# A change to a kernel

A Trainium2 kernel in raw Bass. Each change is traced through the code before it is run; then its result is given, and at the end why.

## The inputs

The reference program's inputs, by name, type and shape:

~~~text
L0_attn_a_x: float32 [4, 1024, 128]
L0_attn_a_w_qkv: float32 [384, 128]
L0_attn_a_w_fc: float32 [128, 128]
L0_attn_a_b_fc: float32 [128]
L0_attn_a_gamma: float32 [128]
L0_attn_a_beta: float32 [128]
L0_attn_b_Wq: float32 [128, 1024]
L0_attn_b_Wk: float32 [128, 512]
L0_attn_b_Wv: float32 [128, 512]
L0_attn_b_Wo: float32 [1024, 128]
L0_ffn_gate_w: float32 [128, 8]
L0_ffn_w1: float32 [8, 128, 512]
L0_ffn_w2: float32 [8, 512, 128]
~~~

## The kernel

This version passes the check below. Parts that the changes do not touch are left out, as marked.

~~~python
import concourse.bass as bass
from concourse import mybir
from contextlib import ExitStack
F32 = mybir.dt.float32
F16 = mybir.dt.float16
BF16 = mybir.dt.bfloat16
U32 = mybir.dt.uint32
ALU = mybir.AluOpType
ACT = mybir.ActivationFunctionType
AX_X = mybir.AxisListType.X
P = 128
B, S = 4, 1024
T = S // P
NT = B * T
NH, NKV = 8, 4
GROUP = NH // NKV
E = 8
FC = 4
CAP = 2 * S // E
CH = CAP // P
ROWS = E * B
SCALE = float(P) ** -0.5
EPS = 1e-5
ONE = 8
WS = 64.0
class Steps:
    def __init__(self, sem):
        self.sem, self.base, self.n, self.outer = sem, ONE, 0, []
    @property
    def at(self):
        return self.base + self.n
# ... lines 32 to 35 left out
    def expect(self, n=1):
        self.n += n
        return self.at
    def enter(self, i, per):
        self.outer.append((self.base, self.n, per))
        self.base, self.n = self.base + self.n + i * per, 0
# ... lines 42 to 45 left out
def flat(ap):
    return ap.rearrange("p a b -> p (a b)")
class Net:
    def __init__(self, nc, ctx):
        self.nc, self.ctx = nc, ctx
        self.n = 0
    def sb(self, ctx, name, shape, dt=F32):
        self.n += 1
        return ctx.enter_context(self.nc.sbuf_tensor(f"{name}_{self.n}", shape, dt))
    def ps(self, ctx, name, shape, dt=F32):
        self.n += 1
        return ctx.enter_context(self.nc.psum_tensor(f"{name}_{self.n}", shape, dt))
    def sem(self, ctx, name):
        self.n += 1
        return ctx.enter_context(self.nc.semaphore(f"{name}_{self.n}"))
    def makers(self, ctx):
        self.stage_sems = []
        def sem(name, swdge=False):
            if swdge:
                return self.sem(ctx, name)
            self.stage_sems.append(self.sem(ctx, name))
            return self.stage_sems[-1]
        return (lambda *a: self.sb(ctx, *a)), (lambda *a: self.ps(ctx, *a)), sem
    def raise_sems(self):
        with self.nc.Block() as block:
            @block.sync
            def _(sp):
                for s in self.stage_sems:
                    sp.sem_inc(s, ONE)
def load_stage(net, d, first):
    nc, ctx = net.nc, net.ctx
    net.x = net.sb(ctx, "x", [P, NT, P])
    net.stats = net.sb(ctx, "x_stats", [P, NT, 6])
# ... lines 79 to 83 left out
    net.w = {k: net.sb(ctx, k, [P, n], types.get(k, F32)) for k, n in plain.items()}
    parts = {"w1": E * FC * P, "w2": E * FC * P, "wq": NH * P, "wk": NKV * P, "wv": NKV * P}
    net.hi = {k: net.sb(ctx, k + "_hi", [P, n], F16) for k, n in parts.items()}
    net.lo = {k: net.sb(ctx, k + "_lo", [P, n], F16) for k, n in parts.items()}
    net.w.update({k: net.sb(first, k, [P, n]) for k, n in early.items()})
    net.raw = {k: net.sb(first, k + "_raw", [P, n]) for k, n in parts.items()}
    net.s_raw = {k: net.sem(first, k + "_loaded") for k in parts}
    s_rest = net.sem(first, "rest_loaded")
    s_x = [net.sem(first, f"x_loaded{b}") for b in range(B)]
    with nc.Block() as block:
        @block.sync
        def _(sp):
            x_tiles = d["x"].rearrange("(t p) c -> p t c", p=P)
            n = 0
            for b in range(B):
                sp.dma_start(net.x[:, b * T:(b + 1) * T, :], x_tiles[:, b * T:(b + 1) * T, :]).then_inc(s_x[b], 16)
            for k in (*early, *plain):
                sp.dma_start(net.w[k][:], d[k]).then_inc(s_rest, 16)
                n += 16
            for k in parts:
                sp.dma_start(net.raw[k][:], d[k]).then_inc(net.s_raw[k], 16)
            sp.wait_ge(s_rest, n)
        @block.vector
        def _(dve):
            for b in range(B):
                dve.wait_ge(s_x[b], 16)
                tile_stats(net, b, range(T))
def norm_var(nc, dve, done, sem_var, stats, work, mean):
    me, mo, ve, vo = stats[:, :, 1], stats[:, :, 4], stats[:, :, 2], stats[:, :, 5]
    total, diff, var, sq = work[:, 0, :], work[:, 1, :], work[:, 2, :], work[:, 3, :]
    done.step(nc.vector.tensor_tensor(total, me, mo, ALU.add))
    done.step(nc.vector.tensor_tensor(diff, me, mo, ALU.subtract))
    done.step(nc.vector.tensor_tensor(var, ve, vo, ALU.add))
    dve.wait_ge(done.sem, done.at)
    done.step(nc.vector.tensor_scalar(mean, total, 0.5, None, op0=ALU.mult))
    done.step(nc.vector.tensor_tensor(sq, diff, diff, ALU.mult))
    dve.wait_ge(done.sem, done.at)
    done.step(nc.vector.tensor_scalar(sq, sq, 0.25, EPS, op0=ALU.mult, op1=ALU.add))
    dve.wait_ge(done.sem, done.at)
    sem_var.step(nc.vector.scalar_tensor_tensor(var, var, 1.0 / P, sq, ALU.mult, ALU.add))
def norm_stats(nc, dve, done, sem_var, sem_std, stats, work, mean, rstd):
    norm_var(nc, dve, done, sem_var, stats, work, mean)
# ... lines 126 to 133 left out
def attention_a(net):
    nc, w = net.nc, net.w
    with ExitStack() as ctx:
        sb, ps, sem = net.makers(ctx)
# ... lines 138 to 154 left out
        psC = ps("psC", [P, 512])
        s_var, s_std = sem("var"), sem("std")
        s_dve, s_pool = sem("dve"), sem("pool")
        chunks = [(k, slice(c, min(c + S, raw.shape[1]))) for k, raw in net.raw.items() for c in range(0, raw.shape[1], S)]
        s_high, s_scaled, s_pool_scaled = sem("weights_high"), sem("weights_scaled"), sem("pool_scaled")
# ... lines 160 to 162 left out
        s_xsum, s_v, s_vb, s_c = sem("xsum"), sem("v"), sem("v_b"), sem("c")
        s_s, s_nb, s_exp, s_hn, s_hvar, s_hstd = sem("scores"), sem("nbias"), sem("exp"), sem("hn"), sem("hvar"), sem("hstd")
        net.raise_sems()
        with nc.Block() as block:
            @block.tensor
            def _(pe):
                pe.matmul(psC[:, 0:P], w["wq_a"][:], w["wk_a"][:], start=True, stop=True).then_inc(s_g, 1)
                def turn(b):
                    pe.wait_ge(s_xs, ONE + (b + 1) * T)
                    if b:
                        pe.wait_ge(s_qglo, ONE + b)
                    for t in range(T):
                        last = pe.transpose(psT[:, t * P:(t + 1) * P], xs[b % 2][:, t, :], w["ident"][:])
                    last.then_inc(s_xT, 1)
                def through_wv(b):
                    pe.wait_ge(s_xsum, ONE + b + 1)
                    pe.matmul(psC[:, P:P + 1], w["wv_aT"][:], xsum[:], start=True, stop=True).then_inc(s_v, 1)
                def through_wfc(b):
                    pe.wait_ge(s_vb, ONE + b + 1)
                    pe.matmul(psC[:, 2 * P:3 * P], vsum_b[:], w["wfc_T"][:], start=True, stop=True).then_inc(s_c, 1)
                def queries(b):
                    pe.wait_ge(s_xlo, ONE + b + 1)
                    if b == 0:
                        pe.wait_ge(s_glo, ONE + 1)
                    hi, lo = xT_hi[b % 2], xT_lo[b % 2]
                    for c in range(2):
                        cols = slice(c * 512, (c + 1) * 512)
                        for i, (l, r) in enumerate(((g_hi, hi), (g_hi, lo), (g_lo, hi))):
                            last = pe.matmul(psT[:, cols], l[:], r[:, cols], start=(i == 0), stop=(i == 2))
                    last.then_inc(s_qg, 1)
                def scores(b, t):
                    if t == 0:
                        pe.wait_ge(s_qglo, ONE + b + 1)
                    if b * T + t >= 2:
                        pe.wait_ge(s_exp, ONE + b * T + t - 1)
                    r = b % 2
                    for c in range(2):
                        cols = slice(c * 512, (c + 1) * 512)
                        for i, (l, k) in enumerate(((qg_hi, xT_hi), (qg_hi, xT_lo), (qg_lo, xT_hi))):
                            last = pe.matmul(psS[t % 2][:, cols], l[r][:, t * P:(t + 1) * P], k[r][:, cols],
                                             start=(i == 0), stop=(i == 2))
                    last.then_inc(s_s, 1)
                ahead = {3: (turn,), 5: (through_wv,), 6: (through_wfc, queries)}
                for step in (turn, through_wv, through_wfc, queries):
                    step(0)
                for b in range(B):
                    for t in range(T):
                        scores(b, t)
                        if b + 1 < B:
                            for step in ahead.get(t, ()):
                                step(b + 1)
            @block.vector
            def _(dve):
                done, var, std = Steps(s_dve), Steps(s_var), Steps(s_std)
                hvar, hstd = Steps(s_hvar), Steps(s_hstd)
                def settle():
                    dve.wait_ge(done.sem, done.at)
# ... lines 220 to 254 left out
                def add_rows(b):
                    dve.wait_ge(s_exp, ONE + (b + 1) * T)
                    done.step(nc.vector.reciprocal(rinv[:], rowsum[:, b % 2]))
                    settle()
# ... lines 259 to 270 left out
                def rows_var(b):
                    norm_var(nc, dve, done, hvar, hstats, hwork, hmean[:])
# ... lines 273 to 285 left out
                nc.vector.scalar_tensor_tensor(g_lo[:], psC[:, 0:P], WS, g_hi[:], ALU.mult, ALU.subtract).then_inc(s_glo, 1)
                norm_stats(nc, dve, done, var, std, net.stats, work, mean[:], rstd[:])
                for step in (norm_x, sum_x, xT_low, spread_v, take_c, queries_low):
                    step(0)
# ... lines 290 to 310 left out
                tile_stats(net, B - 1, range(T))
            @block.scalar
            def _(act):
                act.wait_ge(s_g, ONE + 1)
                nc.scalar.activation(g_hi[:], psC[:, 0:P], ACT.Copy, scale=WS).then_inc(s_ghi, 1)
                act.wait_ge(s_var, ONE + 1)
                nc.scalar.activation(work[:, 2, :], work[:, 2, :], ACT.Sqrt).then_inc(s_std, 1)
                def xT_high(b):
                    act.wait_ge(s_xsum, ONE + b + 1)
                    if b >= 2:
                        act.wait_ge(s_s, ONE + (b - 1) * T)
                    nc.scalar.activation(xT_hi[b % 2][:], psT[:], ACT.Copy).then_inc(s_xhi, 1)
                def queries_high(b):
                    act.wait_ge(s_qg, ONE + b + 1)
                    nc.scalar.activation(qg_hi[b % 2][:], psT[:], ACT.Copy).then_inc(s_qghi, 1)
                def root(b):
                    act.wait_ge(s_hvar, ONE + b + 1)
                    nc.scalar.activation(hwork[:, 2, :], hwork[:, 2, :], ACT.Sqrt).then_inc(s_hstd, 1)
                xT_high(0)
                queries_high(0)
                def weights(n):
                    k, cols = chunks[n]
                    if cols.start == 0:
                        act.wait_ge(net.s_raw[k], 16)
                    raw = net.raw[k][:, cols]
                    nc.scalar.activation(net.hi[k][:, cols], raw, ACT.Copy, scale=WS).then_inc(s_high, 1)
                    if n % 2 == 0:
                        act.wait_ge(s_high, ONE + n + 1)
                        nc.scalar.activation(raw, raw, ACT.Copy, scale=WS).then_inc(s_scaled, 1)
                ahead = {3: (xT_high,), 6: (queries_high,)}
                for b in range(B):
                    for t in range(T):
                        n = b * T + t
                        act.wait_ge(s_nb, ONE + n + 1)
                        if n >= 2:
                            act.wait_ge(s_exp, ONE + n - 1)
                        nc.scalar.activation(prob[:, t % 2, :], psS[t % 2][:], ACT.Exp, bias=nbias[:, b % 2, t:t + 1],
                                             scale=SCALE / WS, accum_out=rowsum[:, b % 2, t:t + 1]).then_inc(s_exp, 1)
                        if b and t == 2:
                            root(b - 1)
                        if n < len(chunks):
                            weights(n)
                        if b + 1 < B:
                            for step in ahead.get(t, ()):
                                step(b + 1)
                root(B - 1)
            @block.gpsimd
            def _(pool):
                for n, (k, cols) in enumerate(chunks):
                    if n % 2:
                        pool.wait_ge(s_high, ONE + n + 1)
                        nc.gpsimd.tensor_scalar(net.raw[k][:, cols], net.raw[k][:, cols], WS, None, op0=ALU.mult
                                                ).then_inc(s_pool_scaled, 1)
                        pool.wait_ge(s_pool_scaled, ONE + n // 2 + 1)
                    else:
                        pool.wait_ge(s_scaled, ONE + n // 2 + 1)
                    nc.gpsimd.tensor_tensor(net.lo[k][:, cols], net.raw[k][:, cols], net.hi[k][:, cols], ALU.subtract)
                with pool.Fori(0, B - 1) as b:
                    rows = net.x[:, bass.ds(b * T, T), :]
                    pool.wait_ge(s_hn, ONE + (b + 1) * T)
                    nc.gpsimd.tensor_tensor(hn[:], hn[:], w["gamma"][:, None, :].to_broadcast([P, T, P]), ALU.mult).then_inc(s_pool, 1)
                    pool.wait_ge(s_pool, ONE + b * 3 + 1)
                    nc.gpsimd.tensor_tensor(hn[:], hn[:], w["beta"][:, None, :].to_broadcast([P, T, P]), ALU.add).then_inc(s_pool, 1)
                    pool.wait_ge(s_pool, ONE + b * 3 + 2)
                    nc.gpsimd.tensor_tensor(rows, rows, hn[:], ALU.add).then_inc(s_pool, 1)
def ffn(net, xn_dram, out=None):
    with ExitStack() as ctx:
        idx = net.sb(ctx, "idx", [P, CH, ROWS], U32)
        token = net.sb(ctx, "token", [P, CH, ROWS])
        weight = net.sb(ctx, "weight", [P, CH, ROWS])
        ffn_route(net, xn_dram, idx, token, weight)
        ffn_experts(net, xn_dram, idx, token, weight, out)
def ffn_route(net, xn_dram, idx, token, weight):
    nc, w = net.nc, net.w
    PARTS = 3
    UP = 2.0 ** 15
    COLS = 1 + PARTS
    FINE = 32
    COARSE = CAP // FINE
    QUARTERS = P // FINE
    GROUPS = ROWS // QUARTERS
    BITS = 11
    ROUND = 1.5 * 2.0 ** 23
    LEAST = 2.0 ** -126
    MANTISSA = 23
    with ExitStack() as ctx:
        sb, ps, sem = net.makers(ctx)
        work = sb("work", [P, 4, NT])
        mean, rstd = sb("mean", [P, NT]), sb("rstd", [P, NT])
        xs = [sb(f"xs{i}", [P, T, P]) for i in range(2)]
        xT_hi, xT_lo = ([sb(f"xT_{n}{i}", [P, S], F16) for i in range(2)] for n in ("hi", "lo"))
        gate_hi, gate_lo = sb("gate_hi", [P, E], F16), sb("gate_lo", [P, E], F16)
        logits, prob = sb("logits", [P, NT, E]), sb("prob", [P, NT, E])
        pairs = sb("pairs", [P, T, ROWS])
        top, tot = sb("top", [P, NT]), sb("tot", [P, NT])
        trial, higher, lower, step, passed = (sb(n, [P, ROWS]) for n in ("trial", "higher", "lower", "step", "passed"))
        above, equal, taken = (sb(n, [P, T, ROWS], F16) for n in ("above", "equal", "taken"))
        room, slot, part = sb("room", [P, ROWS]), sb("slot", [P, T, ROWS]), sb("part", [P, T, ROWS])
        whole = sb("whole", [P, T, ROWS])
        coarse, fine = sb("coarse", [P, T, ROWS], F16), sb("fine", [P, T, ROWS], F16)
        cols = sb("cols", [P, B, T * E, COLS], F16)
        is_coarse, is_fine = sb("is_coarse", [P, B, T * E, COARSE], F16), sb("is_fine", [P, B, T * E, FINE], F16)
        moved = sb("moved", [P, B, T * E, COLS, COARSE], F16)
        summed = sb("summed", [P, GROUPS, QUARTERS, COARSE])
        psT = [ps(f"psT{i}", [P, S]) for i in range(2)]
        psL = ps("psL", [P, 512])
        psC = ps("psC", [P, 512])
        psR = ps("psR", [P, 512])
        lists = psT[0][:].rearrange("p (g q k c) -> p g q k c", g=GROUPS, q=QUARTERS, k=COLS)
        s_var, s_std, s_dve = sem("var"), sem("std"), sem("dve")
        s_xs, s_xT, s_xhi, s_xlo, s_lg, s_gate = sem("xs"), sem("xT"), sem("x_hi"), sem("x_lo"), sem("logits"), sem("gate")
        s_xn = [sem(f"xn_dram{i}") for i in range(2)]
        s_sub, s_exp, s_mask, s_count, s_used = sem("sub"), sem("exp"), sem("mask"), sem("count"), sem("count_used")
        s_rank, s_fine, s_moved, s_listed = sem("rank"), sem("is_fine"), sem("moved"), sem("listed")
        s_numbers = sem("numbers_moved")
        s_coarse, s_cols, s_pairs, s_pool = sem("is_coarse"), sem("cols"), sem("pairs"), sem("pool")
        xn_tiles = xn_dram.rearrange("(t p) c -> p t c", p=P)
        COUNTS = 7 + MANTISSA + 2
        def by_sequence(te):
            return te.rearrange("p b (t e) -> p t b e", t=T)
        def rows_of(tr):
            return tr.rearrange("p t (b e) -> p t b e", b=B)
        def move(engine, b, k):
            return engine.tensor_tensor(moved[:, b, :, k, :], is_coarse[:, b],
                                        cols[:, b, :, k][:, :, None].to_broadcast([P, T * E, COARSE]), ALU.mult)
        def over_tiles(rows):
            return rows[:][:, None, :].to_broadcast([P, T, ROWS])
        net.raise_sems()
        with nc.Block() as block:
            @block.sync
            def _(sp):
                for b in range(B):
                    sp.wait_ge(s_xs, ONE + (b + 1) * T)
                    sp.dma_start(xn_tiles[:, b * T:(b + 1) * T, :], xs[b % 2][:]).then_inc(s_xn[b % 2], 16)
                for i in range(2):
                    sp.wait_ge(s_xn[i], ONE + 16 * B // 2)
            @block.tensor
            def _(pe):
                def turn(b):
                    pe.wait_ge(s_xs, ONE + (b + 1) * T)
                    if b >= 2:
                        pe.wait_ge(s_xlo, ONE + b - 1)
                    for t in range(T):
                        last = pe.transpose(psT[b % 2][:, t * P:(t + 1) * P], xs[b % 2][:, t, :], w["ident"][:])
                    last.then_inc(s_xT, 1)
                turn(0)
                for b in range(B):
                    if b + 1 < B:
                        turn(b + 1)
                    pe.wait_ge(s_xlo, ONE + b + 1)
                    if b == 0:
                        pe.wait_ge(s_gate, ONE + 2)
                    for t in range(T):
                        at = (b * T + t) * E
                        for i, (l, r) in enumerate(((xT_hi, gate_hi), (xT_hi, gate_lo), (xT_lo, gate_hi))):
                            last = pe.matmul(psL[:, at:at + E], l[b % 2][:, t * P:(t + 1) * P], r[:],
                                             start=(i == 0), stop=(i == 2))
                    last.then_inc(s_lg, 1)
                def count(mask):
                    for t in range(T):
                        last = pe.matmul(psC[:, 0:ROWS], w["ones"][:], mask[:, t, :], start=(t == 0), stop=(t == T - 1))
                    last.then_inc(s_count, 1)
                def rank(mask):
                    for t in range(T):
                        for i in range(t + 1):
                            last = pe.matmul(psR[:, t * ROWS:(t + 1) * ROWS], w["upto" if i == t else "ones"][:],
                                             mask[:, i, :], start=(i == 0), stop=(i == t))
                    last.then_inc(s_rank, 1)
                with pe.Fori(0, COUNTS // 4) as n:
                    for i in range(4):
                        pe.wait_ge(s_mask, ONE + 4 * n + i + 1)
                        count(above)
                pe.wait_ge(s_mask, ONE + COUNTS + 1)
                rank(equal)
                pe.wait_ge(s_mask, ONE + COUNTS + 2)
                rank(taken)
                with pe.Fori(0, B) as b:
                    pe.wait_ge(s_fine, ONE + b + 1)
                    pe.wait_ge(s_numbers, ONE + b + 1)
                    pe.wait_ge(s_moved, ONE + PARTS * (b + 1))
                    for g in range(E // QUARTERS):
                        for t in range(T):
                            rows = slice(t * E + g * QUARTERS, t * E + (g + 1) * QUARTERS)
                            group = bass.ds(b * (E // QUARTERS) + g, 1)
                            last = pe.matmul(lists[:, group].rearrange("p a q k c -> p (a q k c)"),
                                             is_fine[:, bass.ds(b, 1), rows, :].rearrange("p a r f -> p (a r f)"),
                                             moved[:, bass.ds(b, 1), rows].rearrange("p a r k c -> p (a r k c)"),
                                             start=(t == 0), stop=(t == T - 1))
                    last.then_inc(s_listed, 1)
            @block.gpsimd
            def _(pool):
                pool.wait_ge(s_pairs, ONE + 1)
                nc.gpsimd.tensor_copy(by_sequence(cols[:, :, :, 0]), w["number"][:][:, :, None, None].to_broadcast([P, T, B, E])
                                      ).then_inc(s_cols, 1)
                nc.gpsimd.tensor_scalar(part[:], pairs[:], UP, None, op0=ALU.mult).then_inc(s_pool, 1)
                for k in range(PARTS):
                    pool.wait_ge(s_pool, ONE + 1 + k)
                    nc.gpsimd.tensor_copy(by_sequence(cols[:, :, :, 1 + k]), rows_of(part[:])).then_inc(s_cols, 1)
                    if k < PARTS - 1:
                        pool.wait_ge(s_cols, ONE + 2 + k)
                        nc.gpsimd.tensor_tensor(rows_of(part[:]), rows_of(part[:]), by_sequence(cols[:, :, :, 1 + k]),
                                                ALU.subtract).then_inc(s_pool, 1)
                pool.wait_ge(s_cols, ONE + COLS)
                for b in range(B):
                    pool.wait_ge(s_coarse, ONE + b + 1)
                    for k in range(1, COLS):
                        move(nc.gpsimd, b, k).then_inc(s_moved, 1)
            @block.scalar
            def _(act):
                act.wait_ge(s_var, ONE + 1)
                nc.scalar.activation(work[:, 2, :], work[:, 2, :], ACT.Sqrt).then_inc(s_std, 1)
                for b in range(B):
                    act.wait_ge(s_xT, ONE + b + 1)
                    if b >= 2:
                        act.wait_ge(s_lg, ONE + b - 1)
                    nc.scalar.activation(xT_hi[b % 2][:], psT[b % 2][:], ACT.Copy).then_inc(s_xhi, 1)
                act.wait_ge(s_sub, ONE + 1)
                nc.scalar.activation(prob[:], prob[:], ACT.Exp).then_inc(s_exp, 1)
            @block.vector
            def _(dve):
                done, var, std, mask, used = Steps(s_dve), Steps(s_var), Steps(s_std), Steps(s_mask), Steps(s_used)
                counts = Steps(s_count)
                def settle():
                    dve.wait_ge(done.sem, done.at)
                norm_stats(nc, dve, done, var, std, net.stats, work, mean[:], rstd[:])
                def norm_x(b):
                    if b >= 2:
                        dve.wait_ge(s_xT, ONE + b - 1)
                        dve.wait_ge(s_xn[b % 2], ONE + 16 * (b // 2))
                    for t in range(T):
                        i = b * T + t
                        nc.vector.tensor_scalar(xs[b % 2][:, t, :], net.x[:, i, :], mean[:, i:i + 1], rstd[:, i:i + 1],
                                                op0=ALU.subtract, op1=ALU.mult).then_inc(s_xs, 1)
                def xT_low(b):
                    dve.wait_ge(s_xhi, ONE + b + 1)
                    nc.vector.tensor_tensor(xT_lo[b % 2][:], psT[b % 2][:], xT_hi[b % 2][:], ALU.subtract).then_inc(s_xlo, 1)
                norm_x(0)
                nc.vector.tensor_scalar(gate_hi[:], w["gate"][:], WS, None, op0=ALU.mult).then_inc(s_gate, 1)
                dve.wait_ge(s_gate, ONE + 1)
                nc.vector.scalar_tensor_tensor(gate_lo[:], w["gate"][:], WS, gate_hi[:], ALU.mult,
                                               ALU.subtract).then_inc(s_gate, 1)
                norm_x(1)
                for b in range(B):
                    xT_low(b)
                    if b + 2 < B:
                        norm_x(b + 2)
                dve.wait_ge(s_lg, ONE + B)
                done.step(nc.vector.tensor_scalar(logits[:].rearrange("p n e -> p (n e)"), psL[:, 0:NT * E], 1.0 / WS, None,
                                                  op0=ALU.mult))
                settle()
                done.step(nc.vector.reduce_max(top[:], logits[:], AX_X))
                settle()
                nc.vector.tensor_tensor(prob[:], logits[:], top[:][:, :, None].to_broadcast([P, NT, E]),
                                        ALU.subtract).then_inc(s_sub, 1)
                done.step(nc.vector.memset(trial[:], LEAST * 2.0 ** 64))
                dve.wait_ge(s_exp, ONE + 1)
                done.step(nc.vector.reduce_sum(tot[:], prob[:], AX_X))
                settle()
                done.step(nc.vector.reciprocal(tot[:], tot[:]))
                settle()
                for b in range(B):
                    rows = slice(b * T, (b + 1) * T)
                    done.step(nc.vector.tensor_tensor(pairs[:, :, b * E:(b + 1) * E], prob[:, rows, :],
                                                      tot[:, rows][:, :, None].to_broadcast([P, T, E]), ALU.mult))
                settle()
                dve.sem_inc(s_pairs, 1)
                def probe(up):
                    mask.step(nc.vector.tensor_tensor(above[:], pairs[:], over_tiles(trial), ALU.is_ge))
                    up()
                    settle()
                    dve.wait_ge(s_count, counts.expect())
                    done.step(nc.vector.scalar_tensor_tensor(passed[:], psC[:, 0:ROWS], float(CAP), higher[:],
                                                             ALU.is_ge, ALU.mult))
                    settle()
                    done.step(nc.vector.tensor_tensor(trial[:], lower[:], passed[:], ALU.max))
                    settle()
                for k in reversed(range(7)):
                    def exponent():
                        up, down = (2.0 ** 2 ** (k - 1), 2.0 ** -2 ** (k - 1)) if k else (1.0, 0.5)
                        done.step(nc.vector.tensor_scalar(higher[:], trial[:], up, None, op0=ALU.mult))
                        done.step(nc.vector.tensor_scalar(lower[:], trial[:], down, None, op0=ALU.mult))
                    probe(exponent)
                def mantissa():
                    done.step(nc.vector.tensor_scalar(step[:], step[:], 0.5, None, op0=ALU.mult))
                    settle()
                    done.step(nc.vector.tensor_tensor(higher[:], trial[:], step[:], ALU.add))
                    done.step(nc.vector.tensor_tensor(lower[:], trial[:], step[:], ALU.subtract))
                def last_bit():
                    done.step(nc.vector.tensor_copy(higher[:], trial[:]))
                    done.step(nc.vector.tensor_tensor(lower[:], trial[:], step[:], ALU.subtract))
                done.step(nc.vector.tensor_scalar(step[:], trial[:], 0.5, None, op0=ALU.mult))
                done.step(nc.vector.tensor_scalar(trial[:], trial[:], 1.5, None, op0=ALU.mult))
                settle()
                rounds = (MANTISSA - 1) // BITS
                with dve.Fori(0, rounds) as n:
                    for c, per in ((done, 5 * BITS), (mask, BITS), (counts, BITS)):
                        c.enter(n, per)
                    for i in range(BITS):
                        probe(mantissa)
                    for c in (done, mask, counts):
                        c.leave(rounds)
                probe(last_bit)
                reach = trial
                mask.step(nc.vector.tensor_tensor(above[:], pairs[:], over_tiles(reach), ALU.is_ge))
                dve.wait_ge(s_count, counts.expect())
                done.step(nc.vector.scalar_tensor_tensor(reach[:], psC[:, 0:ROWS], float(CAP), reach[:],
                                                         ALU.is_ge, ALU.mult))
                settle()
                mask.step(nc.vector.tensor_tensor(above[:], pairs[:], over_tiles(reach), ALU.is_gt))
                mask.step(nc.vector.tensor_tensor(equal[:], pairs[:], over_tiles(reach), ALU.is_equal))
                dve.wait_ge(s_count, counts.expect())
                done.step(nc.vector.tensor_scalar(room[:], psC[:, 0:ROWS], -1.0, float(CAP), op0=ALU.mult, op1=ALU.add))
                settle()
# ... lines 624 to 628 left out
                settle()
                mask.step(nc.vector.tensor_tensor(taken[:], above[:], equal[:], ALU.add))
                dve.wait_ge(s_mask, mask.at)
                dve.wait_ge(s_rank, ONE + 2)
                done.step(nc.vector.tensor_tensor(slot[:], ranks, taken[:], ALU.mult))
# ... lines 634 to 679 left out
def ffn_experts(net, xn_dram, idx, token, weight, out):
    nc, w = net.nc, net.w
    LOOK = 2
    XB = 4
    UNITS = B * E
    with ExitStack() as ctx:
        sb, ps, sem = net.makers(ctx)
# ... lines 687 to 701 left out
        def parts(hi, lo):
            return ((hi[0], hi[1]), (hi[0], lo[1]), (lo[0], hi[1]))
        net.raise_sems()
        with nc.Block() as block:
            @block.gpsimd
            def _(pool):
                for n in range(UNITS + LOOK + 1):
                    if n >= XB:
                        pool.wait_ge(s_xT, ONE + n - XB + 1)
                    r = n % UNITS
                    for c in range(CH):
                        pool.indirect_dma_start(xg[n % XB][:, c, :], None, xn_dram,
                                                bass.IndirectOffsetOnAxis(ap=idx[:, c, r:r + 1], axis=0)
                                                ).then_inc(s_xg[n % XB], 16)
            @block.tensor
            def _(pe):
                def turn(b, u):
                    pe.wait_ge(s_xg[u % XB], 16 * CH * (b * (E // XB) + u // XB + 1))
                    pe.wait_ge(s_xlo, ONE + b * E + u)
                    for c in range(CH):
                        last = pe.transpose(psX[:, c * P:(c + 1) * P], xg[u % XB][:, c, :], w["ident"][:])
                    last.then_inc(s_xT, 1)
                def up(b, u):
                    pe.wait_ge(s_xlo, ONE + b * E + u + 1)
                    pe.wait_ge(s_gelu, ONE + b * E + u - 1)
                    for f in range(FC):
                        col = (u % E * FC + f) * P
                        for i, (l, r) in enumerate(((net.hi, xg_hi), (net.hi, xg_lo), (net.lo, xg_hi))):
                            last = pe.matmul(psH[u % 2][:, f * CAP:(f + 1) * CAP], l["w1"][:, col:col + P], r[u % 2][:],
                                             start=(i == 0), stop=(i == 2))
                    last.then_inc(s_h, 1)
                def down(b, u):
                    pe.wait_ge(s_hlo, ONE + b * E + u + 1)
                    pe.wait_ge(s_ylo, ONE + b * E + u)
                    for c in range(CH):
                        for f in range(FC):
                            col = (u % E * FC + f) * P
                            for i, (l, r) in enumerate(((hid_hi, net.hi), (hid_hi, net.lo), (hid_lo, net.hi))):
                                last = pe.matmul(psY[:, c * P:(c + 1) * P], l[u % 2][:, f, c * P:(c + 1) * P],
                                                 r["w2"][:, col:col + P], start=(f == 0 and i == 0),
                                                 stop=(f == FC - 1 and i == 2))
                    last.then_inc(s_y, 1)
                def back(b, u):
                    pe.wait_ge(s_ylo, ONE + b * E + u + 1)
                    pe.wait_ge(s_place, ONE + b * E + u + 1)
                    if u == 0:
                        pe.wait_ge(s_round, ONE + b)
                    for t in range(T):
                        for c in range(CH):
                            for i, r in enumerate((y_hi, y_lo)):
                                last = pe.matmul(psA[:, t * P:(t + 1) * P], place[u % 2][:, c, t * P:(t + 1) * P],
                                                 r[u % 2][:, c, :], start=(u == 0 and t % 4 == 0 and c == 0 and i == 0),
                                                 stop=(u == E - 1 and c == CH - 1 and i == 1), skip_group_check=True)
                    last.then_inc(s_back, 1)
                turn(0, 0)
                for u in range(LOOK):
                    up(0, u)
                    turn(0, u + 1)
                with pe.Fori(0, B) as b:
                    for u in range(E):
                        down(b, u)
                        up(b, u + LOOK)
                        turn(b, u + LOOK + 1)
                        back(b, u)
            @block.scalar
            def _(act):
                def cast(b, u):
                    act.wait_ge(s_xT, ONE + b * E + u + 1)
                    act.wait_ge(s_h, ONE + b * E + u - 1)
                    nc.scalar.activation(xg_hi[u % 2][:], psX[:, 0:CAP], ACT.Copy).then_inc(s_xhi, 1)
                def gelu(b, u):
                    act.wait_ge(s_h, ONE + b * E + u + 1)
                    act.wait_ge(s_hlo, ONE + b * E + u - 1)
                    nc.scalar.activation(hid[u % 2][:], psH[u % 2][:], ACT.Gelu_apprx_tanh,
                                         scale=1.0 / WS).then_inc(s_gelu, 1)
                def weigh(b, u):
                    act.wait_ge(s_y, ONE + b * E + u + 1)
                    act.wait_ge(s_back, ONE + b * E + u - 1)
                    for c in range(CH):
                        nc.scalar.activation(y_hi[u % 2][:, c, :], psY[:, c * P:(c + 1) * P], ACT.Copy,
                                             scale=weight[:, c, bass.ds(b * E + u, 1)]).then_inc(s_yhi, 1)
                cast(0, 0)
                for u in range(LOOK):
                    gelu(0, u)
                    cast(0, u + 1)
                with act.Fori(0, B) as b:
                    for u in range(E):
                        weigh(b, u)
                        gelu(b, u + LOOK)
                        cast(b, u + LOOK + 1)
            @block.vector
            def _(dve):
                def low(b, u):
                    dve.wait_ge(s_xhi, ONE + b * E + u + 1)
                    nc.vector.tensor_tensor(xg_lo[u % 2][:], psX[:, 0:CAP], xg_hi[u % 2][:], ALU.subtract).then_inc(s_xlo, 1)
                def split(b, u):
                    dve.wait_ge(s_gelu, ONE + b * E + u + 1)
                    dve.wait_ge(s_y, ONE + b * E + u - 1)
                    nc.vector.tensor_copy(hid_hi[u % 2][:].rearrange("p f s -> p (f s)"), hid[u % 2][:]).then_inc(s_hhi, 1)
                    dve.wait_ge(s_hhi, ONE + b * E + u + 1)
                    nc.vector.tensor_tensor(hid_lo[u % 2][:].rearrange("p f s -> p (f s)"), hid[u % 2][:],
                                            hid_hi[u % 2][:].rearrange("p f s -> p (f s)"), ALU.subtract).then_inc(s_hlo, 1)
                def places(b, u):
                    dve.wait_ge(s_back, ONE + b * E + u - 1)
                    for c in range(CH):
                        last = nc.vector.tensor_scalar(place[u % 2][:, c, :], w["iota"][:], token[:, c, bass.ds(b * E + u, 1)],
                                                       None, op0=ALU.is_equal)
                    last.then_inc(s_place, 1)
                def weigh_low(b, u):
                    dve.wait_ge(s_yhi, ONE + CH * (b * E + u + 1))
                    for c in range(CH):
                        last = nc.vector.scalar_tensor_tensor(y_lo[u % 2][:, c, :], psY[:, c * P:(c + 1) * P],
                                                              weight[:, c, bass.ds(b * E + u, 1)], y_hi[u % 2][:, c, :],
                                                              ALU.mult, ALU.subtract)
                    last.then_inc(s_ylo, 1)
                low(0, 0)
                for u in range(LOOK):
                    split(0, u)
                    low(0, u + 1)
                def finish(b):
                    dve.wait_ge(s_round, ONE + b + 1)
                    rows = net.x[:, bass.ds(b * T, T), :]
                    nc.vector.tensor_tensor(rows, rows, rounded[:].rearrange("p (t c) -> p t c", t=T),
                                            ALU.add).then_inc(s_added, 1)
                    if out is None:
                        dve.wait_ge(s_added, ONE + b + 1)
                        tile_stats(net, b, range(T))
                def sequence(b, before):
                    for u in range(E):
                        places(b, u)
                        weigh_low(b, u)
                        split(b, u + LOOK)
                        low(b, u + LOOK + 1)
                        if before is not None and u == 2:
                            finish(before)
                    dve.wait_ge(s_back, ONE + b * E + E)
                    if before is not None:
                        dve.wait_ge(s_added, ONE + b)
                    nc.vector.tensor_copy(rounded[:], psA[:]).then_inc(s_round, 1)
                sequence(0, None)
                with dve.Fori(0, B - 1) as b:
                    sequence(b + 1, b)
                finish(B - 1)
            @block.sync
            def _(sp):
                if out is not None:
                    out_tiles = out.rearrange("(t p) c -> p t c", p=P)
                    for b in range(B):
                        sp.wait_ge(s_added, ONE + b + 1)
                        sp.dma_start(out_tiles[:, b * T:(b + 1) * T, :], net.x[:, b * T:(b + 1) * T, :]).then_inc(s_out, 16)
                    sp.wait_ge(s_out, ONE + 16 * B)
def attention_b(net):
    nc, w = net.nc, net.w
    PAIRS = GROUP * T // 2
    PROJ = GROUP + 2
    HEAD = [("pair", 0), ("pair", 1), ("proj", 0), ("pair", 2), ("pair", 3), ("proj", 1),
            ("pair", 4), ("pair", 5), ("proj", 2), ("pair", 6), ("pair", 7), ("proj", 3)]
    STEPS, LOOK = NKV * len(HEAD), 2
    NP = NKV * PAIRS
    SLOTS = {k - PROJ: ("proj", k) for k in range(PROJ)}
# ... lines 862 to 865 left out
    HALF = P // 2
    CHUNKS = 3
    with ExitStack() as ctx:
        sb, ps, sem = net.makers(ctx)
# ... lines 870 to 883 left out
        psO = ps("psO", [P, 512])
        s_var, s_std, s_dve = sem("var"), sem("std"), sem("dve")
        s_xs, s_xT, s_xhi, s_xlo = sem("xs"), sem("xT"), sem("x_hi"), sem("x_lo")
        s_slot = sem("slot_written")
        s_rope, s_rot, s_rsum, s_v = sem("roped"), sem("rotated"), sem("rot_sum"), sem("v")
        s_s, s_nb, s_exp, s_p = ([sem(f"{n}{z}") for z in range(2)] for n in ("scores", "nbias", "exp", "p"))
        s_T, s_Ts, s_o, s_os, s_y, s_ys = sem("p_T"), sem("pT_sb"), sem("o"), sem("oT_sb"), sem("y"), sem("y_added")
        def unit(a, z):
            m = a % (T // 2)
            return a % PAIRS // (T // 2), (T - 1 - m if z == 0 else m), a // PAIRS
        def score_bank(k, z):
            return psM if z else psS[k % 2]
        def slot_of(a):
            return a // PAIRS * len(HEAD) + (0, 1, 3, 4, 6, 7, 9, 10)[a % PAIRS]
        def until(eng, s, b, per, n):
            if isinstance(b, int) and b * per + n <= 0:
                return
            eng.wait_ge(s, ONE + b * per + n)
        def pe_scores(pe, b, a, z):
# ... lines 903 to 905 left out
            if z:
                until(pe, s_exp[1], b, NP, a)
            if a % (T // 2) == 0:
                until(pe, s_rot, b, NKV * (GROUP + 1), j * (GROUP + 1) + 2 + g)
# ... lines 910 to 936 left out
        def pe_write(pe, b, k):
            kind, n = SLOTS[k]
            if k - 2 >= -PROJ:
                before, m = SLOTS[k - 2]
                if before == "pair":
                    until(pe, s_exp[0], b, NP, m + 1)
                elif m % PROJ < GROUP + 1:
                    until(pe, s_rope, b, 3 * NKV * (GROUP + 1), 3 * (m // PROJ * (GROUP + 1) + m % PROJ + 1))
# ... lines 945 to 951 left out
            g, q, j = unit(a, z)
            until(pe, s_p[z], b, NP, a + 1)
            for c in range(0, q + 1, 4):
                n = CHUNKS * a + (2 if z else c // 4)
                until(pe, s_Ts, b, CHUNKS * NP, n - 1)
                for i in range(c, min(q + 1, c + 4)):
                    at = n % 2 * 512 + (i - c) * P
                    last = pe.transpose(psT[:, at:at + P], prob[z][a % 2][:, i * P:(i + 1) * P], w["ident"][:])
                last.then_inc(s_T, 1)
        def pe_values(pe, b, a, z):
            g, q, j = unit(a, z)
            until(pe, s_Ts, b, CHUNKS * NP, CHUNKS * a + (3 if z else 2))
            if not z:
                until(pe, s_os, b, NP, a)
                if a % PAIRS == 0:
                    until(pe, s_v, b, NKV, j + 1)
            for i in range(q + 1):
                last = pe.matmul(psO[:, (1 - z) * P:(2 - z) * P], v[j % 2][:, i * P:(i + 1) * P],
                                 probT[z][a % 2][:, i * P:(i + 1) * P], start=(i == 0), stop=(i == q))
            last.then_inc(s_o, 1)
        def xs_of(b):
            return prob[0][b % 2]
        def dve_xT_low(dve, b):
            dve.wait_ge(s_xhi, ONE + b + 1)
            nc.vector.tensor_tensor(xT_lo[:, b * S:(b + 1) * S], psT[:], xT_hi[:, b * S:(b + 1) * S],
                                    ALU.subtract).then_inc(s_xlo, 1)
        def dve_rope(dve, b, k, n):
            j, i = divmod(n, PROJ)
            m = j * (GROUP + 1) + i
            until(dve, s_slot, b, NKV * PROJ, n + 1)
            until(dve, s_rot, b, NKV * (GROUP + 1), m - 1)
            src = psS[k % 2]
            nc.vector.tensor_tensor(by_cos[m % 2][:], src[:], w["cos"][:], ALU.mult).then_inc(s_rope, 1)
            for lo, hi in ((0, HALF), (HALF, 0)):
                nc.vector.tensor_tensor(by_sin[m % 2][lo:lo + HALF, :], src[hi:hi + HALF, :], w["sin"][hi:hi + HALF, :],
                                        ALU.mult).then_inc(s_rope, 1)
        def dve_max(dve, b, a, z, done):
            g, q, j = unit(a, z)
            until(dve, s_s[z], b, NP, a + 1)
            done.step(nc.vector.reduce_max(nmax[:, z, a % NP:a % NP + 1], score_bank(slot_of(a), z)[:, 0:(q + 1) * P], AX_X,
                                           negate=True))
            dve.wait_ge(done.sem, done.at)
            nc.vector.tensor_scalar(nbias[:, z, a % NP:a % NP + 1], nmax[:, z, a % NP:a % NP + 1], SCALE / (WS * WS), None,
                                    op0=ALU.mult).then_inc(s_nb[z], 1)
        def dve_divide(dve, b, a, z, done):
            g, q, j = unit(a, z)
            until(dve, s_exp[z], b, NP, a + 1)
            done.step(nc.vector.reciprocal(rinv[:, z, a % NP:a % NP + 1], rowsum[:, z, a % NP:a % NP + 1]))
            dve.wait_ge(done.sem, done.at)
            p = prob[z][a % 2][:, 0:(q + 1) * P]
            nc.vector.tensor_scalar(p, p, rinv[:, z, a % NP:a % NP + 1], 1.0 / WS, op0=ALU.mult, op1=ALU.mult).then_inc(s_p[z], 1)
        def dve_take(dve, b, k, done):
            kind, n = SLOTS[k]
            if kind == "pair":
                dve_max(dve, b, n, 0, done)
            elif n % PROJ < GROUP + 1:
                dve_rope(dve, b, k, n)
        def act_exp(act, b, a, z):
            g, q, j = unit(a, z)
            until(act, s_nb[z], b, NP, a + 1)
            until(act, s_T, b, CHUNKS * NP, CHUNKS * (a - 2) + (3 if z else 2))
            width = (q + 1) * P
            nc.scalar.activation(prob[z][a % 2][:, 0:width], score_bank(slot_of(a), z)[:, 0:width], ACT.Exp,
                                 bias=nbias[:, z, a % NP:a % NP + 1], scale=SCALE / (WS * WS),
                                 accum_out=rowsum[:, z, a % NP:a % NP + 1]).then_inc(s_exp[z], 1)
        def act_take(act, b, k):
            kind, n = SLOTS[k]
            if kind == "pair":
                act_exp(act, b, n, 0)
            elif n % PROJ == GROUP + 1:
                until(act, s_slot, b, NKV * PROJ, n + 1)
                j = n // PROJ
                until(act, s_o, b, 2 * NP, 2 * PAIRS * (j - 1))
                nc.scalar.activation(v[j % 2][:], psS[k % 2][:], ACT.Copy).then_inc(s_v, 1)
        def act_probT(act, b, a, z):
            g, q, j = unit(a, z)
            for c in range(0, q + 1, 4):
                n = CHUNKS * a + (2 if z else c // 4)
                until(act, s_T, b, CHUNKS * NP, n + 1)
                width = (min(q + 1, c + 4) - c) * P
                until(act, s_o, b, 2 * NP, 2 * (a - 2) + 1 + z)
                nc.scalar.activation(probT[z][a % 2][:, c * P:c * P + width], psT[:, n % 2 * 512:n % 2 * 512 + width],
                                     ACT.Copy).then_inc(s_Ts, 1)
        def act_oT(act, b, a):
            g, q, j = unit(a, 1)
            until(act, s_o, b, 2 * NP, 2 * a + 2)
            if a == 0:
                until(act, s_y, b, 2, 0)
            out = oT[:, j * GROUP + g, q:T - q:T - 1 - 2 * q, :]
            nc.scalar.activation(out, psO[:, 0:2 * P].rearrange("p (z c) -> p z c", z=2), ACT.Copy).then_inc(s_os, 1)
        net.raise_sems()
        with nc.Block() as block:
            @block.tensor
            def _(pe):
                for k in range(-PROJ, LOOK):
                    b = k + PROJ
                    if b < B:
                        pe.wait_ge(s_xs, ONE + (b + 1) * T)
                        if b:
                            pe.wait_ge(s_xlo, ONE + b + 1)
                        for t in range(T):
                            last = pe.transpose(psT[:, t * P:(t + 1) * P], xs_of(b)[:, t * P:(t + 1) * P], w["ident"][:])
                        last.then_inc(s_xT, 1)
                    if b == 0:
                        pe.wait_ge(s_xlo, ONE + 2)
                    pe_write(pe, 0, k)
                pe_scores(pe, 0, 0, 1)
                with pe.Fori(0, B) as b:
                    for k in range(STEPS):
                        kind, a = SLOTS[k]
                        if kind == "pair":
                            if a == 0:
                                until(pe, s_ys, b, 2, 0)
                            pe_turn(pe, b, a, 0)
                            pe_scores(pe, b, a + 1, 1)
                        pe_write(pe, b, k + LOOK)
                        if kind == "pair":
                            pe_turn(pe, b, a, 1)
                            pe_values(pe, b, a, 0)
                            pe_values(pe, b, a, 1)
                    until(pe, s_os, b, NP, NP)
                    until(pe, s_Ts, b, CHUNKS * NP, CHUNKS * NP)
                    for t in range(T):
                        for h in range(NH):
                            last = pe.matmul(psT[:, t * P:(t + 1) * P], oT[:, h, t, :], w["wo"][:, h * P:(h + 1) * P],
                                             start=(h == 0), stop=(h == NH - 1))
                        if t % 4 == 3:
                            last.then_inc(s_y, 1)
            @block.vector
            def _(dve):
                done, var, std = Steps(s_dve), Steps(s_var), Steps(s_std)
                nc.vector.memset(xT_hi[:, B * S:], 0.0).then_inc(s_xlo, 1)
                nc.vector.memset(xT_lo[:, B * S:], 0.0).then_inc(s_dve, 1)
                done.expect()
                norm_stats(nc, dve, done, var, std, net.stats, work, mean[:], rstd[:])
                def norm_x(b):
                    if b >= 2:
                        dve.wait_ge(s_xT, ONE + b - 1)
                    for t in range(T):
                        i = b * T + t
                        nc.vector.tensor_scalar(xs_of(b)[:, t * P:(t + 1) * P], net.x[:, i, :], mean[:, i:i + 1],
                                                rstd[:, i:i + 1], op0=ALU.subtract, op1=ALU.mult).then_inc(s_xs, 1)
                norm_x(0)
                norm_x(1)
                for k in range(-PROJ, LOOK):
                    b = k + PROJ
                    if b < B:
                        dve_xT_low(dve, b)
                        if b + 2 < B:
                            norm_x(b + 2)
                    dve_take(dve, 0, k, done)
                dve_max(dve, 0, 0, 1, done)
                dve_divide(dve, 0, 0, 0, done)
                with dve.Fori(0, B) as b:
                    done.enter(b, 4 * NP)
                    for k in range(STEPS):
                        kind, a = SLOTS[k]
                        if kind == "pair":
                            dve_divide(dve, b, a, 1, done)
                        if SLOTS[k + 1][0] == "pair":
                            dve_divide(dve, b, SLOTS[k + 1][1], 0, done)
                        if kind == "pair":
                            dve_max(dve, b, a + 1, 1, done)
                        dve_take(dve, b, k + LOOK, done)
                    done.leave(B)
                    for c in range(2):
                        until(dve, s_y, b, 2, c + 1)
                        rows = net.x[:, bass.ds(b * T + c * 4, 4), :]
                        nc.vector.tensor_tensor(rows, psT[:, c * 512:(c + 1) * 512].rearrange("p (t c) -> p t c", t=4), rows,
                                                ALU.add).then_inc(s_ys, 1)
                        dve.wait_ge(s_ys, ONE + 2 * b + c + 1)
                        tile_stats(net, b, range(c * 4, (c + 1) * 4))
            @block.gpsimd
            def _(pool):
                R = GROUP + 1
                def rotate(n, i, r):
                    m = (r * R + i) % 2
                    cos, sin, hi, lo = by_cos[m], by_sin[m], qk_hi[r][i], qk_lo[r][i]
                    if i == 0 and not isinstance(n, int):
                        pool.wait_ge(s_s[0], ONE + n * PAIRS - PAIRS)
                        pool.wait_ge(s_s[1], ONE + n * PAIRS - PAIRS)
                    pool.wait_ge(s_rope, ONE + 3 * (n * R + i + 1))
                    nc.gpsimd.tensor_tensor(hi[:], cos[:], sin[:], ALU.add).then_inc(s_rsum, 1)
                    nc.gpsimd.tensor_tensor(cos[:], cos[:], sin[:], ALU.add).then_inc(s_rsum, 1)
                    pool.wait_ge(s_rsum, ONE + 2 * (n * R + i + 1))
                    nc.gpsimd.tensor_tensor(lo[:], cos[:], hi[:], ALU.subtract).then_inc(s_rot, 1)
                for i in range(R):
                    rotate(0, i, 0)
                with pool.Fori(0, B * NKV // 2) as h:
                    for r in range(2):
                        for i in range(R):
                            rotate(2 * h + r + 1, i, 1 - r)
            @block.scalar
            def _(act):
                act.wait_ge(s_var, ONE + 1)
                nc.scalar.activation(work[:, 2, :], work[:, 2, :], ACT.Sqrt).then_inc(s_std, 1)
                for b in range(B):
                    act.wait_ge(s_xT, ONE + b + 1)
                    nc.scalar.activation(xT_hi[:, b * S:(b + 1) * S], psT[:], ACT.Copy).then_inc(s_xhi, 1)
                for k in range(-PROJ, LOOK):
                    act_take(act, 0, k)
                act_exp(act, 0, 0, 1)
                with act.Fori(0, B) as b:
                    for k in range(STEPS):
                        kind, a = SLOTS[k]
                        if kind == "pair":
                            act_probT(act, b, a, 0)
                            act_exp(act, b, a + 1, 1)
                            act_probT(act, b, a, 1)
                        act_take(act, b, k + LOOK)
                        if kind == "pair":
                            act_oT(act, b, a)
def build(nc, d, out):
    with ExitStack() as ctx:
        net = Net(nc, ctx)
# ... lines 1167 to 1169 left out
        xn_dram = nc.dram_tensor("xn", (B * S, P), F32, kind="Internal").ap()
# ... lines 1171 to 1173 left out
def kernel(**inputs):
# ... lines 1175 to 1208 left out
    d = {k: nc.dram_tensor(f"in_{k}", v.shape, mybir.dt.from_np(v.dtype), kind="ExternalInput").ap()
         for k, v in arrays.items()}
    out = nc.dram_tensor("out", (B * S, P), F32, kind="ExternalOutput").ap()
# ... lines 1212 to 1215 left out
~~~

## The check

Each version is built for the chip and then run in the instruction-level simulator with its race detector on. The run must end, and the outputs must be finite and agree with the reference within bounds. A version can fail by a data race, a semaphore race, a deadlock, NaN or inf, wrong values, a read of memory that it has not written, or a refusal by the build. The simulator fills memory that was never written with NaN and refuses most reads of bytes that still belong to an earlier tile.

## Change 1, to the kernel above

~~~diff
--- before.py
+++ after.py
@@ -1039,8 +1039,11 @@
                 until(act, s_y, b, 2, 0)
             out = oT[:, j * GROUP + g, q:T - q:T - 1 - 2 * q, :]
             nc.scalar.activation(out, psO[:, 0:2 * P].rearrange("p (z c) -> p z c", z=2), ACT.Copy).then_inc(s_os, 1)
-        net.raise_sems()
         with nc.Block() as block:
+            @block.sync
+            def _(sp):
+                for q in net.stage_sems:
+                    sp.sem_inc(q, ONE)
             @block.tensor
             def _(pe):
                 for k in range(-PROJ, LOOK):
~~~

### Trace

1. The single hunk, in `attention_b`:
 - It removes `net.raise_sems()`, a separate `nc.Block()` in which SP added ONE = 8 to each entry of `net.stage_sems`.
 - It adds a `@block.sync` body to the working block, with `for q in net.stage_sems: sp.sem_inc(q, ONE)`. It touches every stage semaphore (s_var, s_xs, s_xT, s_dve, s_s, s_T and so on). No buffer, bank, shape or index changes.

2. Are the names and the engine legal? `net.makers(ctx)` runs at the head of `attention_b` and resets `self.stage_sems = []`, so the list holds this stage's semaphores only. The printed block has no other sync body, and `sp.sem_inc` is the call that `raise_sems` itself makes. The loop's `q` is local to the inner function, so the `q` of `unit` is unaffected. This closes.

3. What did the removed block provide? Every wait in the working block came after the whole bias of 8, because the bias stood in an earlier block. Now SP, PE, DVE, ACT and Pool start the same block together. The Trainium skill's architecture page says that each engine has its own instruction stream and synchronizes with the others only through semaphores. The SP body waits on nothing, and no engine waits for it separately. SP's +8 on each semaphore is therefore unordered with that semaphore's ordinary producer.

4. Does anything deadlock? The first ACT wait is `act.wait_ge(s_var, ONE + 1)`, value 9. It needs DVE's 1 and SP's 8, and SP always arrives because it never blocks. DVE itself waits on `done.sem`. After the `xT_lo` memset (1) and three steps in `norm_var`, `done.at` is 12, again 4 + 8. SP fills it. No cycle arises.

5. Can data be used too early? SP gives at most 8, so a value of at least 8 + n proves at least n producer increments, whether or not SP has run. Example: `pe.wait_ge(s_xs, ONE + (b + 1) * T)` at b = 0 waits for 16, so at least 8 came from `norm_x(0)`, which comes before `norm_x(1)` in DVE's stream. A middle case, b = 1, waits for 24 and proves 16. The last, b = 3, waits for 40 and proves 32. Values in memory stay guarded by the count.

6. Can one wait be met by different increments? Take s_xs again. DVE runs `norm_x(0)` then `norm_x(1)`; `if b >= 2: dve.wait_ge(s_xT, ...)` holds back neither, so DVE can deliver 16 increments with no PE progress. PE's first wait is for 16. Two histories satisfy it: SP's 8 plus DVE's 8, or DVE's 16 with SP not yet there.

7. Does an earlier wait on DVE force SP's s_xs increment first? `norm_stats` needs s_dve raised, and the var/std exchange with ACT needs s_var and s_std raised. SP's increments of those are separate from its increment of s_xs. If s_xs comes later in the list than s_dve (the printed creation order is `s_var, s_std, s_dve` and then `s_xs`), passing the s_dve waits says nothing of s_xs. So the order is open, and both histories of step 6 are reachable. This is a semaphore race in the check's own terms.

8. Are other waits in the same state? Even a wait for 9, such as `act.wait_ge(s_xT, ONE + b + 1)` at b = 0, has two unordered contributors, SP's +8 and PE's +1, and either may be the one that completes it. In the Fori, `until` does not skip: at b = 0, a = 0, z = 0, `act_probT` waits `s_o` at ONE − 3 = 5. Only SP can meet that, since PE's first `s_o` increment needs `s_Ts` from this ACT code. That one is unambiguous, though its releasing increment is now concurrent.

9. What of the end of the stage? SP's body is inside the block that holds the uses, so the increments are issued within it. How semaphores are cleared or reused between stages sits in unprinted lines or the builder; the verdict does not rest on it.

10. Weighing: no deadlock, no early data use and no illegal operand was found. The fault on every semaphore is the unordered +8 beside the producer's increments, and the s_xs wait for 16 has two concrete ways of being met. The forecast is a report of a semaphore race, likely at one of the first waits of `attention_b`. The version passes only if the detector tolerates counts that add up safely in any order.

Verdict before the run: it fails with a semaphore race (chance of passing: 14 in 100).

### Result

The version failed with a semaphore race.

~~~text
SemaphoreRace: PE (I-4057) waits for semaphore $184 xs_267 >= 16, which can be met by SP (I-4031) (incremented it to 8), DVE (I-6177) (incremented it to 9), DVE (I-6178) (incremented it to 10), DVE (I-6179) (incremented it to 11), DVE (I-6180) (incremented it to 12), DVE (I-6181) (incremented it to 13), DVE (I-6182) (incremented it to 14), DVE (I-6183) (incremented it to 15), DVE (I-6184) (incremented it to 16) and also by DVE (I-6177) (incremented it to 9), DVE (I-6178) (incremented it to 10), DVE (I-6179) (incremented it to 11), DVE (I-6180) (incremented it to 12), DVE (I-6181) (incremented it to 13), DVE (I-6182) (incremented it to 14), DVE (I-6183) (incremented it to 15), DVE (I-6184) (incremented it to 16), DVE (I-6185) (incremented it to 17), DVE (I-6186) (incremented it to 18), DVE (I-6187) (incremented it to 19), DVE (I-6188) (incremented it to 20), DVE (I-6189) (incremented it t
~~~

## Trying a fix

Step 6 found it: PE's wait for xs_267 >= 16, met by SP's 8 plus DVE's 9 to 16, or by DVE increments alone (message cut). DVE must start counting after every raise; gating it suffices, since PE, ACT and Pool first wait on counts DVE supplies.

~~~diff
--- before.py
+++ after.py
@@ -886,4 +886,5 @@
         s_xs, s_xT, s_xhi, s_xlo = sem("xs"), sem("xT"), sem("x_hi"), sem("x_lo")
         s_slot = sem("slot_written")
+        raised = net.sem(ctx, "raised")
         s_rope, s_rot, s_rsum, s_v = sem("roped"), sem("rotated"), sem("rot_sum"), sem("v")
         s_s, s_nb, s_exp, s_p = ([sem(f"{n}{z}") for z in range(2)] for n in ("scores", "nbias", "exp", "p"))
@@ -1045,4 +1046,5 @@
                 for q in net.stage_sems:
                     sp.sem_inc(q, ONE)
+                sp.sem_inc(raised, 1)
             @block.tensor
             def _(pe):
@@ -1084,4 +1086,5 @@
             def _(dve):
                 done, var, std = Steps(s_dve), Steps(s_var), Steps(s_std)
+                dve.wait_ge(raised, 1)
                 nc.vector.memset(xT_hi[:, B * S:], 0.0).then_inc(s_xlo, 1)
                 nc.vector.memset(xT_lo[:, B * S:], 0.0).then_inc(s_dve, 1)
~~~

SP issues all raises before `raised`, and DVE waits for it before its first increment. PE's first wait (`s_xs`, 16), ACT's (`s_var`, 9) and Pool's (`s_rope`, 11) all need DVE, so every producer increment follows the raises. SP waits on nothing, so no cycle appears. `raised` stays outside `stage_sems` and must start at 0, as `s_xg` appears to. One more semaphore and unprinted handling of semaphores between stages are the remaining risks, both small. Chance of passing: 90 in 100.

The patched version passed the check.

The run confirms that ordering SP's raises before DVE's first increment removes the report; the patched version was not run on a chip. That cures the fault and keeps the raises in the working Block. It gives up the overlap of the two `xT_hi` and `xT_lo` memsets and `norm_stats` with them, although the reported wait needed only the raise of `s_xs` first. The forecast's "as `s_xg` appears to" is a guess at a left-out line.

## Why change 1 failed

The rule comes from the message: different increments must not be able to satisfy one wait. Before the change, `net.raise_sems()` stood in an earlier Block and ordered the bias before every wait. By the code a chip would not be harmed at this wait (not run): SP adds at most 8, so the count still proves all of `norm_x(0)`, and a late SP only delays PE.

The trace in hindsight. Step 6 decided it, with step 7 showing that the `s_dve` waits do not bring SP's `s_xs` increment forward.

Step 8 is false where it puts the `s_xT` wait "in the same state"; that either increment "may be the one that completes it" is true but is not that fault. PE gives `s_xT` only B = 4 increments, so 9 always needs SP's 8. At b = 0 the ninth is PE's first, because the next turn waits for `s_xlo` at 10, which needs ACT past this wait. One set meets it.

Step 10's "The fault on every semaphore" falls with it: `s_xT`, and the `s_o` wait for 5 that only SP can meet, are not ambiguous. Step 3's "on each semaphore" is also too wide: PE's first `s_o` increment needs ACT past that wait for 5, so SP's +8 on `s_o` comes before it.

To carry over. When a semaphore's starting bias is moved into the Block that waits on it, check for each wait whether the producer alone can reach the threshold without the bias. If it can do so before the wait passes, and the bias is ordered neither before or after the increment that gets there nor before or after the wait, two different sets of increments can meet the wait, even though the count still protects the data.
